# A change to a kernel

A Trainium2 kernel in Tile. Each change is traced through the code before it is run; then its result is given, and at the end why.

## The inputs

From the reference program:

~~~python
kernel_name = 'mk_decoder_preln_d2_seqx_r4_d5b6ad'
~~~

The reference program's inputs, by name, type and shape:

~~~text
x: float32 [4, 512, 256]
ctx_512: float32 [4, 1024, 128]
L0_attn_Wq: float32 [256, 256]
L0_attn_bq: float32 [256]
L0_attn_Wk: float32 [256, 256]
L0_attn_bk: float32 [256]
L0_attn_Wv: float32 [256, 256]
L0_attn_bv: float32 [256]
L0_xattn_Wk: float32 [256, 256]
L0_xattn_bk: float32 [256]
L0_xattn_Wq: float32 [256, 256]
L0_xattn_bq: float32 [256]
L0_xattn_Wv: float32 [256, 256]
L0_xattn_bv: float32 [256]
L0_xattn_Wck: float32 [128, 256]
L0_xattn_bck: float32 [256]
L0_xattn_Wcq: float32 [256, 256]
L0_xattn_bcq: float32 [256]
L0_xattn_Wcv: float32 [128, 256]
L0_xattn_bcv: float32 [256]
L0_xattn_Wp: float32 [256, 256]
L0_xattn_bp: float32 [256]
L0_ffn_weight: float32 [256, 256]
L0_ffn_bias: float32 [256]
L1_attn_W_qkv: float32 [256, 768]
L1_attn_b_qkv: float32 [768]
L1_attn_W_out: float32 [256, 256]
L1_attn_b_out: float32 [256]
L1_attn_w_sur: float32 [256]
L1_attn_b_sur: float32 []
L1_attn_threshold: float32 []
L1_xattn_ln1_g: float32 [256]
L1_xattn_ln1_b: float32 [256]
L1_xattn_ln2_g: float32 [256]
L1_xattn_ln2_b: float32 [256]
L1_xattn_a1_wq: float32 [16, 256, 32]
L1_xattn_a1_wk: float32 [16, 256, 32]
L1_xattn_a1_wv: float32 [16, 256, 32]
L1_xattn_a1_li1_w: float32 [512, 256]
L1_xattn_a1_li1_b: float32 [256]
L1_xattn_a1_lnx_g: float32 [256]
L1_xattn_a1_lnx_b: float32 [256]
L1_xattn_a1_lny_g: float32 [256]
L1_xattn_a1_lny_b: float32 [256]
L1_xattn_a1_ln3_g: float32 [256]
L1_xattn_a1_ln3_b: float32 [256]
L1_xattn_a1_li2_w: float32 [256, 1024]
L1_xattn_a1_li2_b: float32 [1024]
L1_xattn_a1_li3_w: float32 [1024, 256]
L1_xattn_a1_li3_b: float32 [256]
L1_xattn_a2_wq: float32 [16, 256, 32]
L1_xattn_a2_wk: float32 [16, 128, 32]
L1_xattn_a2_wv: float32 [16, 128, 32]
L1_xattn_a2_li1_w: float32 [512, 256]
L1_xattn_a2_li1_b: float32 [256]
L1_xattn_a2_lnx_g: float32 [256]
L1_xattn_a2_lnx_b: float32 [256]
L1_xattn_a2_lny_g: float32 [128]
L1_xattn_a2_lny_b: float32 [128]
L1_xattn_a2_ln3_g: float32 [256]
L1_xattn_a2_ln3_b: float32 [256]
L1_xattn_a2_li2_w: float32 [256, 1024]
L1_xattn_a2_li2_b: float32 [1024]
L1_xattn_a2_li3_w: float32 [1024, 256]
L1_xattn_a2_li3_b: float32 [256]
L1_ffn_Wg: float32 [256, 8]
L1_ffn_bg: float32 [8]
L1_ffn_W1: float32 [8, 256, 1024]
L1_ffn_b1: float32 [8, 1024]
L1_ffn_W2: float32 [8, 1024, 256]
L1_ffn_b2: float32 [8, 256]
~~~

## The kernel

This version passes the check below. Parts that the changes do not touch are left out, as marked.

~~~python
from contextlib import ExitStack
import numpy as np
import concourse.bass as bass
import concourse.tile as tile
from concourse import mybir
from concourse._compat import with_exitstack
from concourse.masks import make_identity
F32 = mybir.dt.float32
I32 = mybir.dt.int32
AF = mybir.ActivationFunctionType
ALU = mybir.AluOpType
AX = mybir.AxisListType
ACT = mybir.EngineType.Activation
P = 128
B, T, C = 4, 512, 256
TC, CC = 1024, 128
NT = T // P
NCT = TC // P
NTILE = B * NT
NEG = -1.0e30
@with_exitstack
def decoder_kernel(ctx: ExitStack, tc: tile.TileContext, a: dict, out: bass.AP):
    nc = tc.nc
    V, G, S, PE = nc.vector, nc.gpsimd, nc.scalar, nc.tensor
    def ts(i, n=P):
        return slice(i * n, (i + 1) * n)
    def mid_bc(ap, n):
        return ap.unsqueeze(1).to_broadcast([ap.shape[0], n, ap.shape[1]])
    def last_bc(ap, n):
        return ap.unsqueeze(len(ap.shape)).to_broadcast([*ap.shape, n])
    def pool(stack, name, bufs):
        return stack.enter_context(tc.tile_pool(name=name, bufs=bufs, reuse_waits="tile"))
    const = pool(ctx, "const", 1)
    small = pool(ctx, "small", 4)
    zpool = pool(ctx, "z", 2)
    psum = ctx.enter_context(tc.tile_pool(name="psum", bufs=2, space=bass.MemoryType.PSUM))
    def ps_sc():
        return psum.tile([P, 2, 512], F32, name="ps_sc", tag="sc")
    def ps_acc():
        return psum.tile([P, 512], F32, name="ps_acc", tag="acc")
    def ps_m():
        return psum.tile([P, 512], F32, name="ps_m", tag="m")
    x = const.tile([P, NTILE, C], F32, name="x", tag="x")
    for b in range(B):
        nc.sync.dma_start(x[:, ts(b, NT), :], a["x"][b].rearrange("(t p) c -> p t c", p=P))
    ident = const.tile([P, P], F32, name="ident", tag="ident")
    make_identity(nc, ident)
    def causal(name, sign):
        t = const.tile([P, P], F32, name=name, tag=name)
        G.memset(t, 0.0)
        G.affine_select(
            out=t, in_=t, pattern=[[-sign, P]], compare_op=ALU.is_ge, fill=NEG, base=0, channel_multiplier=sign
        )
        return t
    cmask, cmaskT = causal("cmask", 1), causal("cmaskT", -1)
    def block_first(hs):
        t = const.tile([P, P], F32, name=f"blk{hs}", tag=f"blk{hs}")
        G.memset(t, 0.0)
        for j in range(P // hs):
            G.memset(t[hs * j : hs * j + 1, hs * j : hs * (j + 1)], 1.0)
        return t
    blk = {32: block_first(32), 64: block_first(64)}
    aug64 = const.tile([P, 1], F32, name="aug64", tag="aug64")
# ... lines 64 to 66 left out
    vaug64 = const.tile([P, 2, 64], F32, name="vaug64", tag="vaug64")
    G.memset(vaug64, 0.0)
    G.memset(vaug64[:, :, 0:1], 1.0)
    def load(pl, name, src, shape, tag=None, eng=None):
        t = pl.tile(shape, F32, name=name, tag=tag or name)
        (eng or nc.sync).dma_start(t, src)
        return t
    def load_bc(pl, name, n):
        t = pl.tile([P, 1, n], F32, name=name, tag=name)
        nc.sync.dma_start(t, a[name].partition_broadcast(P))
        return t.rearrange("p o n -> p (o n)")
    def rows(name):
        return a[name].rearrange("(c p) n -> p c n", p=P)
    def ln_stats(src, n):
        st = small.tile([P, n, 6], F32, name="ln_st", tag="ln_st")
        mv = small.tile([P, n, 2], F32, name="ln_mv", tag="ln_mv")
        for i in range(n):
            V.bn_stats(st[:, i, :], src[:, i, :])
            V.bn_aggr(mv[:, i, :], st[:, i, :])
        ve = small.tile([P, n], F32, name="ln_ve", tag="ln_ve")
        V.tensor_scalar_add(ve, mv[:, :, 1], 1e-5)
        r = small.tile([P, n], F32, name="ln_r", tag="ln_r")
        S.activation(r, ve, AF.Sqrt)
        V.reciprocal(r, r)
        t = small.tile([P, n], F32, name="ln_t", tag="ln_t")
        V.tensor_mul(t, r, r)
        V.tensor_mul(t, t, ve)
        V.tensor_scalar(t, t, -0.5, 1.5, ALU.mult, ALU.add)
        V.tensor_mul(r, r, t)
        return mv, r
    def ln(src, n=NT, c=C, dst=None):
        mv, r = ln_stats(src, n)
        z = zpool.tile([P, n, c], F32, name="ln_z", tag="ln_z") if dst is None else dst
        for i in range(n):
            V.tensor_scalar(z[:, i, :], src[:, i, :], mv[:, i, 0:1], r[:, i : i + 1], ALU.subtract, ALU.mult)
        return z
    def to_T(z, evac, nch=2):
        for c in range(nch):
            ps = ps_m()
            for t in range(NT):
                PE.transpose(ps[:, ts(t)], z[:, t, ts(c)], ident)
            evac(c, ps)
    def copy_T(z, dst):
        to_T(z, lambda c, ps: (S.copy if c % 2 else V.tensor_copy)(dst[:, c, :], ps))
    def add_to(dst, ps):
        V.tensor_add(dst, ps, dst)
    def attention(wk, ptp, qT, kT, v, nkt, mode, scale, hs, dst):
        nh_ = P // hs
        halves = nkt * P // 512
        mx = small.tile([P, NT, nh_, halves], F32, name="mx", tag=f"mx{hs}_{halves}")
        for qt in range(NT):
            for pr in range(nh_ // 2):
                for hf in range(halves):
                    ps = ps_sc()
                    n = (qt + 1) * P if mode == "causal" else 512
                    for jj in range(2):
                        r = ts(2 * pr + jj, hs)
                        PE.matmul(
                            ps[:, jj, 0:n], qT[r, ts(qt)], kT[r, hf * 512 : hf * 512 + n], start=True, stop=True
                        )
                    if mode == "causal":
                        V.tensor_add(ps[:, :, ts(qt)], ps[:, :, ts(qt)], mid_bc(cmask, 2))
                    V.tensor_reduce(mx[:, qt, ts(pr, 2), hf], ps[:, :, 0:n], AX.X, ALU.max)
        nm = wk.tile([P, NT, P], F32, name="nm", tag="nm")
        G.memset(nm, 0.0)
        V.tensor_reduce(
            nm.rearrange("p t (j s) -> p t j s", s=hs)[:, :, :, 0], mx, AX.X, ALU.max, negate=True
        )
        ps = ps_m()
        for qt in range(NT):
            PE.transpose(ps[:, ts(qt)], nm[:, qt, :], ident)
        qa = wk.tile([P, T], F32, name="qa", tag="qa")
        V.tensor_add(qa, ps, qT)
        acc = ps_acc()
        for kt in range(nkt):
            c0 = kt * P if mode == "causal" else 0
            last = kt == nkt - 1
            for pr in range(nh_ // 2):
# ... lines 145 to 150 left out
                pt = ptp.tile([P, 2, T], F32, name="pt", tag="pt")
                S.activation(pt[:, :, c0:], ps[:, :, c0:], AF.Exp, scale=scale)
                if mode == "anti":
                    diag = pt[:, :, ts(kt)]
                    ptm = ptp.tile([P, 2, P], F32, name="ptm", tag="ptm")
# ... lines 156 to 175 left out
        o = wk.tile([P, T], F32, name="o", tag="o")
        S.copy(o, acc)
        ps = ps_m()
        PE.matmul(ps, blk[hs], o, start=True, stop=True)
        r = wk.tile([P, T], F32, name="r", tag="r")
        V.reciprocal(r, ps)
        G.tensor_mul(dst, o, r)
    def proj_T(dst, w, src, cols, nch, bias=None):
        for h in range(src.shape[-1] // 512):
            ps = ps_m()
            for c in range(nch):
                PE.matmul(ps, w[:, c, cols], src[:, c, ts(h, 512)], start=c == 0, stop=c == nch - 1)
            if bias is None:
                S.copy(dst[:, ts(h, 512)], ps)
            else:
                S.activation(dst[:, ts(h, 512)], ps, AF.Identity, bias=bias)
    def proj_v(dst, w, src, cols, nch, bias):
        for h in range(src.shape[-1] // 512):
            ps = ps_m()
            for t in range(4):
                for c in range(nch):
                    PE.matmul(
                        ps[:, ts(t)], src[:, c, ts(4 * h + t)], w[:, c, cols], start=c == 0, stop=c == nch - 1
                    )
            V.tensor_add(dst[:, ts(h, 4), :], ps.rearrange("p (t n) -> p t n", n=P), mid_bc(bias, 4))
    def l0_attn(w1, bc1):
        with ExitStack() as st:
            wk = pool(st, "l1", 2)
            for b in range(B):
                xb = x[:, ts(b, NT), :]
                hT = wk.tile([P, 2, T], F32, name="hT", tag="hT")
                copy_T(ln(xb), hT)
                qkT = wk.tile([P, 4, T], F32, name="qkT", tag="qkT")
                k3 = wk.tile([P, NT, C], F32, name="k3", tag="k3")
                for t in range(NT):
                    ps = ps_acc()
                    for c in range(2):
                        PE.matmul(ps, hT[:, c, ts(t)], w1[:, c, 0:512], start=c == 0, stop=c == 1)
                    qk = wk.tile([P, 2, C], F32, name="qk", tag="qk")
                    V.tensor_add(qk, ps.rearrange("p (h n) -> p h n", n=C), bc1[:, 0:512].rearrange("p (h n) -> p h n", n=C))
                    nmx = small.tile([P, 2], F32, name="nmx", tag="nmx")
                    V.tensor_reduce(nmx, qk, AX.X, ALU.max, negate=True)
                    sm = small.tile([P, 2], F32, name="sm", tag="sm")
                    for h in range(2):
                        S.activation(qk[:, h, :], qk[:, h, :], AF.Exp, bias=nmx[:, h : h + 1], accum_out=sm[:, h : h + 1])
                    V.reciprocal(sm, sm)
                    for h in range(2):
                        V.tensor_scalar_mul(qk[:, h, :], qk[:, h, :], sm[:, h : h + 1])
                    ps = ps_m()
                    for c in range(2):
                        PE.matmul(ps[:, 0:C], hT[:, c, ts(t)], w1[:, c, 512:768], start=c == 0, stop=c == 1)
                    vb = wk.tile([P, C], F32, name="vb", tag="vb")
                    V.tensor_add(vb, ps[:, 0:C], bc1[:, 512:768])
                    G.tensor_mul(k3[:, t, :], vb, qk[:, 1, :])
                    ps = ps_m()
                    for h in range(2):
                        for c in range(2):
                            PE.transpose(ps[:, ts(2 * h + c)], qk[:, h, ts(c)], ident)
                    S.copy(qkT[:, :, ts(t)], ps.rearrange("p (h n) -> p h n", n=P))
                klT = wk.tile([P, 2, 64], F32, name="klT", tag="klT")
                for c in range(2):
                    V.tensor_reduce(
                        klT[:, c, :], qkT[:, 2 + c, :].rearrange("p (l s) -> p l s", s=8), AX.X, ALU.add
                    )
                V.tensor_scalar_mul(klT, klT, 0.125)
                ps = ps_m()
                for t in range(NT):
                    for c in range(2):
                        PE.matmul(ps[:, ts(t, 64)], qkT[:, 2 + c, ts(t)], klT[:, c, :], start=c == 0, stop=c == 1)
                k2 = wk.tile([P, NT, 64], F32, name="k2", tag="k2")
                V.tensor_copy(k2, ps[:, 0:256].rearrange("p (t n) -> p t n", n=64))
                ps = ps_m()
                for t in range(NT):
                    PE.matmul(ps[0:64, 0:C], k2[:, t, :], k3[:, t, :], start=t == 0, stop=t == NT - 1)
                md = wk.tile([64, C], F32, name="md", tag="md")
                V.tensor_copy(md, ps[0:64, 0:C])
                ps = ps_m()
                for c in range(2):
                    PE.matmul(ps[0:64, :], klT[:, c, :], qkT[:, c, :], start=c == 0, stop=c == 1)
                k1 = wk.tile([64, T], F32, name="k1", tag="k1")
                S.copy(k1, ps[0:64, :])
                for t in range(NT):
                    ps = ps_m()
                    PE.matmul(ps[:, 0:C], k1[:, ts(t)], md, start=True, stop=True)
                    add_to(xb[:, t, :], ps[:, 0:C])
    def context_T(ctxT, cnT, pvc):
        with ExitStack() as st:
            cp = pool(st, "ctx", 2)
            for b in range(B):
                for h in range(2):
                    ct = cp.tile([P, NT, CC], F32, name="ct", tag="ct")
                    nc.sync.dma_start(ct, a["ctx"][b, ts(h, 512), :].rearrange("(t p) c -> p t c", p=P))
                    raw, nrm = ctxT[:, b, 0, ts(h, 512)], cnT[:, b, 0, ts(h, 512)]
                    to_T(ct, lambda c, ps: S.copy(raw, ps), nch=1)
                    to_T(
                        ln(ct, c=CC),
                        lambda c, ps: V.tensor_scalar(nrm, ps, pvc[:, 0:1], pvc[:, 1:2], ALU.mult, ALU.add),
                        nch=1,
                    )
    def l0_xattn(w, wc, wp, bq, bc2, ctxT):
        with ExitStack() as st:
            wk = pool(st, "l2", 2)
            ptp = pool(st, "l2p", 3)
            yp = pool(st, "l2y", 1)
            for b in range(B):
                xb = x[:, ts(b, NT), :]
                cb = ctxT[:, b, :, :]
                hT = wk.tile([P, 2, T], F32, name="hT", tag="hT")
                copy_T(ln(xb), hT)
                G.tensor_add(xb, xb, mid_bc(bc2[:, 1024:1280], NT))
                yT = yp.tile([P, 4, T], F32, name="yT", tag="yT")
                for g in range(4):
                    cols = ts(g)
                    qT = wk.tile([P, T], F32, name="qT", tag="qT")
                    kT = wk.tile([P, T], F32, name="kT", tag="kT")
                    v = wk.tile([P, NT, P], F32, name="v", tag="v")
                    proj_T(qT, w["q"], hT, cols, 2, bq[:, g : g + 1])
                    proj_T(kT, w["k"], hT, cols, 2, bq[:, 4 + g : 5 + g])
                    proj_v(v, w["v"], hT, cols, 2, bc2[:, g * P : (g + 1) * P])
                    qcT = wk.tile([P, T], F32, name="qcT", tag="qcT")
                    kcT = wk.tile([P, TC], F32, name="kcT", tag="kcT")
                    vc = wk.tile([P, NCT, P], F32, name="vc", tag="vc")
                    proj_T(qcT, w["cq"], hT, cols, 2, bq[:, 8 + g : 9 + g])
                    proj_T(kcT, wc["ck"], cb, cols, 1, bq[:, 12 + g : 13 + g])
                    proj_v(vc, wc["cv"], cb, cols, 1, bc2[:, 512 + g * P : 512 + (g + 1) * P])
                    yc = wk.tile([P, T], F32, name="yc", tag="yc")
                    attention(wk, ptp, qT, kT, v, NT, "causal", 0.25, 32, yT[:, g, :])
                    attention(wk, ptp, qcT, kcT, vc, NCT, "full", 0.25, 32, yc)
                    G.tensor_add(yT[:, g, :], yT[:, g, :], yc)
                for t in range(NT):
                    ps = ps_m()
                    for g in range(4):
                        PE.matmul(ps[:, 0:C], yT[:, g, ts(t)], wp[:, g, :], start=g == 0, stop=g == 3)
                    add_to(xb[:, t, :], ps[:, 0:C])
    def quantise(wk, z, n, name):
        nb = n * 8
        zb = z.rearrange("p t (k s) -> p (t k) s", s=32)
        def big(nm):
            return wk.tile([P, nb, 32], F32, name=nm, tag=f"{name}_{nm}")
        sc = wk.tile([P, nb], F32, name="sc", tag=f"{name}_sc")
        V.tensor_reduce(sc, zb, AX.X, ALU.max, apply_absolute_value=True)
        V.tensor_scalar(sc, sc, 1.0 / 7.5, 1e-30, ALU.mult, ALU.max)
        rs = wk.tile([P, nb], F32, name="rs", tag=f"{name}_rs")
        V.reciprocal(rs, sc)
        v = big("v")
        V.tensor_mul(v, zb, last_bc(rs, 32))
        V.tensor_scalar(v, v, -7.5, 7.5, ALU.max, ALU.min)
        s = big("s")
        t = big("t")
        G.tensor_mul(t, v, v)
        V.tensor_scalar(s, t, 4.0, 1.0, ALU.is_ge, ALU.add)
        V.tensor_scalar(t, t, 16.0, 2.0, ALU.is_ge, ALU.mult)
        G.tensor_add(s, s, t)
        V.tensor_scalar_mul(t, s, 1.5 * 2.0**20)
        r = big("r")
        G.tensor_add(r, v, t)
        G.tensor_sub(r, r, t)
        G.tensor_sub(v, r, v)
        V.scalar_tensor_tensor(t, s, 0.0625, v, ALU.mult, ALU.is_le)
        V.scalar_tensor_tensor(t, t, 0.125, s, ALU.mult, ALU.mult)
        G.tensor_sub(r, r, t)
        G.tensor_mul(r, r, last_bc(sc, 32))
        return r.rearrange("p (t k) s -> p t (k s)", k=8)
    def l0_ffn(wn, bc3):
        with ExitStack() as st:
            wk = pool(st, "l3", 2)
            one = pool(st, "l3w", 1)
            wd = quantise(one, wn, 2, "w")
            wT = one.tile([P, 2, C], F32, name="wT", tag="wT")
            for c in range(2):
                ps = ps_m()
                for o in range(2):
                    PE.transpose(ps[:, ts(o)], wd[:, o, ts(c)], ident)
                V.tensor_copy(wT[:, c, :], ps[:, 0:C])
            for b in range(B):
                xb = x[:, ts(b, NT), :]
                xd = quantise(wk, ln(xb), NT, "x")
                hT = wk.tile([P, 2, T], F32, name="hT", tag="hT")
                copy_T(xd, hT)
                G.tensor_add(xb, xb, mid_bc(bc3, NT))
                for t in range(NT):
                    ps = ps_m()
                    for c in range(2):
                        PE.matmul(ps[:, 0:C], hT[:, c, ts(t)], wT[:, c, :], start=c == 0, stop=c == 1)
                    add_to(xb[:, t, :], ps[:, 0:C])
    def l1_attn(wqkv, wo, bc4):
        with ExitStack() as st:
# ... lines 363 to 365 left out
            bpos = one.tile([P, 1], F32, name="bpos", tag="bpos")
            bneg = one.tile([P, 1], F32, name="bneg", tag="bneg")
            hb = one.tile([P, 1], F32, name="hb", tag="hb")
# ... lines 369 to 371 left out
            thr = bc4[:, 1281:1282]
            def horner(dst, m, coef):
                V.tensor_scalar_mul(dst, m, coef[0])
                for c in coef[1:]:
                    V.scalar_tensor_tensor(dst, dst, c, m, ALU.add, ALU.mult)
                V.tensor_scalar_add(dst, dst, 1.0)
            def stage_qkv(b):
                xb = x[:, ts(b, NT), :]
                z = ln(xb)
                hT = wk.tile([P, 2, T], F32, name="hT", tag="hT")
                copy_T(z, hT)
                G.tensor_add(xb, xb, mid_bc(bc4[:, 768:1024], NT))
                spk = wk.tile([P, NT], F32, name="spk", tag="spk")
# ... lines 385 to 389 left out
                qk = one.tile([P, NT, 32, 16], F32, name="qk", tag="qk")
                v = wk.tile([P, NT, C], F32, name="v", tag="v")
                mk = wk.tile([P, NT, 32], F32, name="mk", tag="mk")
                for t in range(NT):
# ... lines 394 to 402 left out
                    sq = one.tile([P, 32, 16], F32, name="sq", tag="sq")
# ... lines 404 to 407 left out
                def sm_tile(nm):
                    return one.tile([P, NT * 32], F32, name=nm, tag=nm)
# ... lines 410 to 424 left out
                mi = wk.tile([P, NT * 32], I32, name="mi", tag="mi")
# ... lines 426 to 435 left out
                qT = one.tile([P, 4, T], F32, name="qT4", tag="qT4")
                kT = one.tile([P, 4, T], F32, name="kT4", tag="kT4")
                for t in range(NT):
                    hy = one.tile([P, 32, 32], F32, name="hy", tag="hy")
# ... lines 440 to 449 left out
            def stage_dist(u, qt, hh):
                n = (qt + 1) * P
                s = wk.tile([P, 8, T], F32, name="s", tag="s")
                for gg in range(2):
                    g = 2 * hh + gg
                    for pr in range(2):
# ... lines 456 to 459 left out
                        mh = wk.tile([P, 2, T], F32, name="mh", tag="mh")
                        V.tensor_scalar_max(mh[:, :, 0:n], ps[:, :, 0:n], 0.5 + 2.0**-24)
                        sp = wk.tile([P, 2, T], F32, name="sp", tag="sp")
# ... lines 463 to 467 left out
            def stage_out(u, qt, hh, s, y):
# ... lines 469 to 477 left out
                lm = small.tile([P, 8], F32, name="lm", tag="lm")
# ... lines 479 to 481 left out
                sm = small.tile([P, 8], F32, name="sm8", tag="sm8")
# ... lines 483 to 488 left out
                for gg in range(2):
                    pt = one.tile([P, NT, 4, P], F32, name="ptT", tag="ptT")
# ... lines 491 to 506 left out
                if hh == 1:
# ... lines 508 to 511 left out
                    yT = wk.tile([P, 2, P], F32, name="yT", tag="yT")
# ... lines 513 to 517 left out
            with tc.manual_schedule(engines={ACT}):
                pending = None
                for b in range(B):
# ... lines 521 to 524 left out
                    for qt in range(NT):
                        y = wk.tile([P, 16, 16], F32, name="y", tag="y")
# ... lines 527 to 531 left out
                stage_out(*pending)
    def affine(dst, src, g, b):
        G.tensor_mul(dst, src, mid_bc(g, NT))
        G.tensor_add(dst, dst, mid_bc(b, NT))
    def l1_xattn(cnT):
        with ExitStack() as st:
# ... lines 538 to 543 left out
            def weights(pfx, nk):
                w = {}
                w["q"] = load(one, "wq", rows(f"{pfx}_wq"), [P, 2, 1024], eng=nc.sync)
                w["k"] = load(one, "wk", rows(f"{pfx}_wk"), [P, nk, 1024], tag="wk", eng=nc.sync)
                w["v"] = load(one, "wv", rows(f"{pfx}_wv"), [P, nk, 1024], tag="wv", eng=nc.sync)
                w["li1"] = load(one, "li1", rows(f"{pfx}_li1"), [P, 8, C], eng=nc.sync)
                w["li2"] = load(one, "li2", rows(f"{pfx}_li2"), [P, 2, 1024], eng=nc.sync)
                w["li3"] = load(one, "li3", rows(f"{pfx}_li3"), [P, 8, C], eng=nc.sync)
                return w
            def mha(w, pv, x1, b, cross, bl1, bl3):
                xnT = wk.tile([P, 2, T], F32, name="xnT", tag="xnT")
                ynT = None if cross else xp.tile([P, 2, T], F32, name="ynT", tag="ynT")
                def evac(c, ps):
                    V.tensor_scalar(xnT[:, c, :], ps, pv[:, c : c + 1], pv[:, 2 + c : 3 + c], ALU.mult, ALU.add)
                    if not cross:
                        V.tensor_scalar(ynT[:, c, :], ps, pv[:, 4 + c : 5 + c], pv[:, 6 + c : 7 + c], ALU.mult, ALU.add)
                to_T(ln(x1), evac)
                kv, nkc, nkt = (cnT[:, b, :, :], 1, NCT) if cross else (ynT, 2, NT)
                yT = xp.tile([P, 8, T], F32, name="yT5", tag="wide")
                for g in range(8):
                    qT = wk.tile([P, T], F32, name="qT", tag="qT")
                    kT = wk.tile([P, nkt * P], F32, name="kT", tag="kT")
                    v = wk.tile([P, nkt, P], F32, name="v", tag="v")
# ... lines 567 to 570 left out
                xo = xp.tile([P, NT, C], F32, name="xo", tag="xo")
# ... lines 572 to 577 left out
                nT = wk.tile([P, 2, T], F32, name="nT", tag="xnT")
                def evac3(c, ps):
                    V.tensor_scalar(nT[:, c, :], ps, pv[:, 8 + c : 9 + c], pv[:, 10 + c : 11 + c], ALU.mult, ALU.add)
# ... lines 581 to 583 left out
                hT = xp.tile([P, 8, T], F32, name="hT5", tag="wide")
# ... lines 585 to 594 left out
            x1 = xp.tile([P, NTILE, C], F32, name="x1", tag="x1")
# ... lines 596 to 607 left out
    def l1_ffn():
        with ExitStack() as st:
# ... lines 610 to 616 left out
            iw = one.tile([P, 8], F32, name="iw", tag="iw")
            for e in range(8):
                G.memset(iw[:, e : e + 1], float(8 - e))
            hT = one.tile([P, B, 2, T], F32, name="hT6", tag="hT6")
            cw = one.tile([P, NTILE, 8], F32, name="cw", tag="cw")
            def gate(b):
# ... lines 623 to 628 left out
                def t8(nm):
                    return small.tile([P, NT, 8], F32, name=nm, tag=nm)
                def t1(nm):
                    return small.tile([P, NT], F32, name=nm, tag=nm)
# ... lines 633 to 641 left out
                def top(m, o):
                    V.tensor_reduce(m, p, AX.X, ALU.max)
                    V.tensor_tensor(o, p, last_bc(m, 8), ALU.is_equal)
                    V.tensor_mul(o, o, mid_bc(iw, NT))
                    V.tensor_reduce(mc, o, AX.X, ALU.max)
                    V.tensor_tensor(o, o, last_bc(mc, 8), ALU.is_equal)
# ... lines 648 to 659 left out
                for t in range(NT):
                    PE.transpose(ps[0:8, ts(t)], cw[:, b * NT + t, :], ident)
                cT = small.tile([8, T], F32, name="cT", tag="cT")
                V.tensor_copy(cT, ps[0:8, :])
                for t in range(NT):
                    ps = ps_m()
                    PE.matmul(ps[:, 0:C], cT[:, ts(t)], b2, start=True, stop=True)
                    add_to(xb[:, t, :], ps[:, 0:C])
            for e in range(8):
                w1 = load(wp, "w1", a["w1"][e].rearrange("(c p) n -> p c n", p=P), [P, 2, 1024])
                w2 = load(wp, "w2", a["w2"][e].rearrange("(c p) n -> p c n", p=P), [P, 8, C])
                for b in range(B):
                    if e == 0:
                        gate(b)
                    hid = hp.tile([P, 8, T], F32, name="hid", tag="hid")
                    for f in range(8):
                        ps = ps_acc()
                        for c in range(2):
                            PE.matmul(ps, w1[:, c, ts(f)], hT[:, b, c, :], start=c == 0, stop=c == 1)
                        S.activation(hid[:, f, :], ps, AF.Gelu_apprx_tanh, bias=b1[:, e * 8 + f : e * 8 + f + 1])
                    for t in range(NT):
                        i = b * NT + t
                        ps = ps_m()
                        for f in range(8):
                            PE.matmul(ps[:, 0:C], hid[:, f, ts(t)], w2[:, f, :], start=f == 0, stop=f == 7)
                        V.scalar_tensor_tensor(
                            x[:, i, :], ps[:, 0:C], cw[:, i, e : e + 1], x[:, i, :], ALU.mult, ALU.add
                        )
                        if e == 7:
                            nc.sync.dma_start(out[b, ts(t), :], x[:, i, :])
    late = pool(ctx, "late", 1)
    cnT = late.tile([P, B, 1, TC], F32, name="cnT", tag="cnT")
    pvc = load(const, "pvc", a["pvc"], [P, 2])
    with ExitStack() as mid:
        mp = pool(mid, "mid", 1)
        with ExitStack() as early:
            wp = pool(early, "early", 1)
            w1 = load(wp, "w1", rows("l0_w"), [P, 2, 768])
            bc1 = load_bc(wp, "bc1", 768)
            w = {n: load(wp, f"w2{n}", rows(f"l0x_{n}"), [P, 2, 512], eng=nc.scalar) for n in ("q", "k", "v", "cq")}
            wc = {n: load(wp, f"w2{n}", rows(f"l0x_{n}"), [P, 1, 512], eng=nc.scalar) for n in ("ck", "cv")}
            wo0 = load(wp, "w2p", rows("l0x_p"), [P, 4, C], eng=nc.scalar)
            bq = load(wp, "bq", a["bq"], [P, 16], eng=nc.scalar)
            bc2 = load_bc(wp, "bc2", 1280)
            wn = load(mp, "w3", rows("l0f_w"), [P, 2, C])
            bc3 = load_bc(mp, "bc3", C)
            wqkv = load(mp, "w4", rows("l1_wqkv"), [P, 2, 768])
            wo1 = load(mp, "w4o", rows("l1_wo"), [P, 2, C])
            bc4 = load_bc(mp, "bc4", 1282)
            ctxT = wp.tile([P, B, 1, TC], F32, name="ctxT", tag="ctxT")
            l0_attn(w1, bc1)
            context_T(ctxT, cnT, pvc)
            l0_xattn(w, wc, wo0, bq, bc2, ctxT)
        l0_ffn(wn, bc3)
        l1_attn(wqkv, wo1, bc4)
    l1_xattn(cnT)
    l1_ffn()
def _cols(w, heads, block):
    n = w.shape[0]
    w = w.reshape(n, heads, -1)
    o = np.zeros((n, heads, block), w.dtype)
    o[:, :, 1 : 1 + w.shape[2]] = w
    return o.reshape(n, heads * block)
def _rows(w, heads, block):
    return np.ascontiguousarray(_cols(np.ascontiguousarray(w.T), heads, block).T)
def _bias(b, heads, block, first):
    o = _cols(b[None, :], heads, block).reshape(heads, block)
    o[:, 0] = first
    return o.reshape(-1)
def _per_partition(v):
    return v.reshape(-1, P).T
def _arrays(i):
    i = {k: np.asarray(v) for k, v in i.items()}
    d = {"x": i["x"], "ctx": i["ctx_512"]}
    d["l0_w"] = np.concatenate([i[f"L0_attn_W{n}"] for n in "qkv"], 1)
    d["bc1"] = np.concatenate([i[f"L0_attn_b{n}"] for n in "qkv"])
    for n in ("q", "k", "v", "cq", "ck", "cv"):
        d[f"l0x_{n}"] = _cols(i[f"L0_xattn_W{n}"], 16, 32)
    d["l0x_p"] = _rows(i["L0_xattn_Wp"], 16, 32)
    d["bq"] = np.concatenate(
        [_per_partition(_bias(i[f"L0_xattn_b{n}"], 16, 32, f)) for n, f in (("q", 0), ("k", 1), ("cq", 0), ("ck", 1))], 1
    )
    d["bc2"] = np.concatenate([_bias(i[f"L0_xattn_b{n}"], 16, 32, 1) for n in ("v", "cv")] + [i["L0_xattn_bp"]])
    d["l0f_w"], d["bc3"] = i["L0_ffn_weight"], i["L0_ffn_bias"]
    d["l1_wqkv"], d["l1_wo"] = i["L1_attn_W_qkv"], i["L1_attn_W_out"]
    d["bc4"] = np.concatenate(
        [i[f"L1_attn_{n}"].reshape(-1) for n in ("b_qkv", "b_out", "w_sur", "b_sur", "threshold")]
    )
    pv = []
    for p in ("a1", "a2"):
        for n in ("wq", "wk", "wv"):
            w = i[f"L1_xattn_{p}_{n}"]
            d[f"{p}_{n}"] = _cols(np.ascontiguousarray(w.transpose(1, 0, 2)).reshape(w.shape[1], -1), 16, 64)
        d[f"{p}_li1"] = _rows(i[f"L1_xattn_{p}_li1_w"], 16, 64)
        d[f"{p}_li2"], d[f"{p}_li3"] = i[f"L1_xattn_{p}_li2_w"], i[f"L1_xattn_{p}_li3_w"]
        for n in ("lnx_g", "lnx_b", "lny_g", "lny_b", "ln3_g", "ln3_b", "li2_b"):
            v = _per_partition(i[f"L1_xattn_{p}_{n}"])
            if n.startswith("lny") and v.shape[1] == 1:
                v = np.concatenate([v, v], 1)
            pv.append(v)
    d["pv5"] = np.concatenate([*pv, np.zeros((P, 4), np.float32)], 1)
    d["pvc"] = np.concatenate([_per_partition(i[f"L1_xattn_a2_lny_{n}"]) for n in "gb"], 1)
    names = ["ln1_g", "ln1_b", "ln2_g", "ln2_b", "a1_li1_b", "a1_li3_b", "a2_li1_b", "a2_li3_b"]
    d["bc5"] = np.concatenate([i[f"L1_xattn_{n}"] for n in names])
    d["wg"], d["bg"] = i["L1_ffn_Wg"], i["L1_ffn_bg"]
    d["w1"], d["w2"], d["b2"] = i["L1_ffn_W1"], i["L1_ffn_W2"], i["L1_ffn_b2"]
    d["b1"] = _per_partition(i["L1_ffn_b1"].reshape(-1))
    for n in ("bc1", "bc2", "bc3", "bc4", "bc5", "bg"):
        d[n] = d[n].reshape(1, -1)
    return {k: np.ascontiguousarray(v) for k, v in d.items()}
def kernel(**inputs):
    import concourse.bacc as bacc
    from concourse.bass_utils import run_bass_kernel_spmd
    nc = bacc.Bacc("TRN2", target_bir_lowering=False, num_devices=1)
    arrays = {f"in_{k}": v for k, v in _arrays(inputs).items()}
    args = {
        k[3:]: nc.dram_tensor(k, v.shape, mybir.dt.from_np(v.dtype), kind="ExternalInput").ap() for k, v in arrays.items()
    }
    out = nc.dram_tensor("out_0", (B, T, C), F32, kind="ExternalOutput").ap()
# ... lines 779 to 783 left out
~~~

## The check

Each version is built for the chip and then run in the instruction-level simulator with its race detector on. The run must end, and the outputs must be finite and agree with the reference within bounds. A version can fail by a data race, a semaphore race, a deadlock, NaN or inf, wrong values, a read of memory that it has not written, or a refusal by the build. The simulator fills memory that was never written with NaN and refuses most reads of bytes that still belong to an earlier tile. Tile gives a tile its slot at its first write; tiles of one tag take their slots in the order in which the code first writes them, while other ready work may be reordered; a deadlock over slots is found when the kernel is built.

## Change 1, to the kernel above

~~~diff
--- before.py
+++ after.py
@@ -1,4 +1,6 @@
+from collections import deque
 from contextlib import ExitStack
+from types import SimpleNamespace
 import numpy as np
 import concourse.bass as bass
 import concourse.tile as tile
@@ -33,13 +35,22 @@
     const = pool(ctx, "const", 1)
     small = pool(ctx, "small", 4)
     zpool = pool(ctx, "z", 2)
-    psum = ctx.enter_context(tc.tile_pool(name="psum", bufs=2, space=bass.MemoryType.PSUM))
+    banks = {}
+    def psum_pairs(stack):
+        banks["p"] = stack.enter_context(tc.tile_pool(name="psum", bufs=2, space=bass.MemoryType.PSUM))
+    def psum_ring(stack):
+        banks["s"] = stack.enter_context(tc.tile_pool(name="ring", bufs=7, space=bass.MemoryType.PSUM))
+        banks["a"] = stack.enter_context(tc.tile_pool(name="gather", bufs=1, space=bass.MemoryType.PSUM))
     def ps_sc():
-        return psum.tile([P, 2, 512], F32, name="ps_sc", tag="sc")
+        return banks["p"].tile([P, 2, 512], F32, name="ps_sc", tag="sc")
     def ps_acc():
-        return psum.tile([P, 512], F32, name="ps_acc", tag="acc")
+        return banks["p"].tile([P, 512], F32, name="ps_acc", tag="acc")
     def ps_m():
-        return psum.tile([P, 512], F32, name="ps_m", tag="m")
+        return banks["p"].tile([P, 512], F32, name="ps_m", tag="m")
+    def ring():
+        return banks["s"].tile([P, 512], F32, name="ps_s", tag="s")
+    def gather():
+        return banks["a"].tile([P, 512], F32, name="ps_g", tag="g")
     x = const.tile([P, NTILE, C], F32, name="x", tag="x")
     for b in range(B):
         nc.sync.dma_start(x[:, ts(b, NT), :], a["x"][b].rearrange("(t p) c -> p t c", p=P))
@@ -100,6 +111,25 @@
         for i in range(n):
             V.tensor_scalar(z[:, i, :], src[:, i, :], mv[:, i, 0:1], r[:, i : i + 1], ALU.subtract, ALU.mult)
         return z
+    mhalf = const.tile([P, NT], F32, name="mhalf", tag="mhalf")
+    G.memset(mhalf, -0.5)
+    def ln_pow(src, n, c, z):
+        st = small.tile([P, n, 6], F32, name="ln_st", tag="ln_st")
+        mv = small.tile([P, n, 2], F32, name="ln_mv", tag="ln_mv")
+        for i in range(n):
+            V.bn_stats(st[:, i, :], src[:, i, :])
+            V.bn_aggr(mv[:, i, :], st[:, i, :])
+        ve = small.tile([P, n], F32, name="ln_ve", tag="ln_ve")
+        V.tensor_scalar_add(ve, mv[:, :, 1], 1e-5)
+        r = small.tile([P, n], F32, name="ln_r", tag="ln_r")
+        G.tensor_tensor(r, ve, mhalf[:, 0:n], ALU.pow)
+        t = small.tile([P, n], F32, name="ln_t", tag="ln_t")
+        V.tensor_mul(t, r, r)
+        V.tensor_mul(t, t, ve)
+        V.tensor_scalar(t, t, -0.5, 1.5, ALU.mult, ALU.add)
+        V.tensor_mul(r, r, t)
+        for i in range(n):
+            V.tensor_scalar(z[:, i, :], src[:, i, :], mv[:, i, 0:1], r[:, i : i + 1], ALU.subtract, ALU.mult)
     def to_T(z, evac, nch=2):
         for c in range(nch):
             ps = ps_m()
@@ -272,41 +302,243 @@
                         lambda c, ps: V.tensor_scalar(nrm, ps, pvc[:, 0:1], pvc[:, 1:2], ALU.mult, ALU.add),
                         nch=1,
                     )
+    class Stream:
+        def __init__(self, jobs, lead, ptp, wk, one, qap, nms):
+            self.jobs, self.lead, self.ptp, self.wk, self.one, self.qap, self.nms = jobs, lead, ptp, wk, one, qap, nms
+            self.later = {}
+            self.t = 0
+        def after(self, steps, fn):
+            self.later.setdefault(self.t + steps, []).append(fn)
+        def d_tile(self, u, i, j):
+            if u.causal:
+                qt, hf = NT - 1 - i, 0
+                n = (qt + 1) * P
+            else:
+                qt, hf, n = i // u.halves, i % u.halves, 512
+            r = ts(j, 32)
+            ps = ring()
+            PE.matmul(ps[:, 0:n], u.qT[r, ts(qt)], u.kT[r, hf * 512 : hf * 512 + n], start=True, stop=True)
+            m = u.mx[:, qt, j, hf : hf + 1]
+            if u.causal:
+                junk = self.one.tile([P, T], F32, name="junk", tag="junk")
+                V.tensor_tensor_reduce(junk[:, 0:n], ps[:, 0:n], self.dmask[:, T - n : T], 1.0, NEG, ALU.add, ALU.max, m)
+            else:
+                V.tensor_reduce(m, ps[:, 0:n], AX.X, ALU.max)
+        def a_tile(self, u, i, j):
+            r = ts(j, 32)
+            c0 = i * P if u.causal else 0
+            ps = ring()
+            PE.matmul(ps[:, c0:], u.kT[r, ts(i)], u.qa[r, c0:], start=True, stop=True)
+            S.activation(u.pt[:, j, c0:], ps[:, c0:], AF.Exp, scale=u.scale)
+        def begin(self, u):
+            u.mx = small.tile([P, NT, 4, u.halves], F32, name="mx", tag=f"mx{u.halves}")
+        def maxima(self, u):
+            nm = self.nms[u.n % len(self.nms)]
+            nv = nm.rearrange("p t (j s) -> p t j s", s=32)[:, :, :, 0]
+            V.tensor_reduce(nv, u.mx, AX.X, ALU.max, negate=True)
+            def place():
+                ps = ring()
+                for qt in range(NT):
+                    PE.transpose(ps[:, ts(qt)], nm[:, qt, :], ident)
+                u.qa = self.qap.tile([P, T], F32, name="qa", tag="qa")
+                V.tensor_add(u.qa, ps, u.qT)
+            self.after(1, place)
+        def outputs(self, u, i, pt, acc):
+            c0 = i * P if u.causal else 0
+            for j in range(4):
+                PE.matmul(acc[ts(j, 32), c0:], u.v(i, j), pt[:, j, c0:], start=i == 0, stop=i == u.nkt - 1)
+            if i == u.nkt - 1:
+                o = self.wk.tile([P, T], F32, name="o", tag="o")
+                S.copy(o, acc)
+                self.after(1, lambda: u.done(o))
+        def run(self):
+            d_items, a_items = [], []
+            for n, u in enumerate(self.jobs):
+                u.n = n
+                u.first_d = len(d_items)
+                d_items += [(u, i) for i in range(NT * u.halves)]
+                a_items += [(u, i) for i in range(u.nkt)]
+            work = deque()
+            for u in self.jobs:
+                work += [(u.first_d + last, u.first_d + early, f) for early, last, f in u.prep]
+            work = deque(sorted(work, key=lambda e: e[0]))
+            acc = None
+            prev = None
+            steps = len(a_items) + self.lead
+            for t in range(steps + 2):
+                self.t = t
+                forced = False
+                while work and work[0][0] <= t:
+                    work.popleft()[2]()
+                    forced = True
+                d = d_items[t] if t < len(d_items) else None
+                a = a_items[t - self.lead] if 0 <= t - self.lead < len(a_items) else None
+                if d and d[1] == 0:
+                    self.begin(d[0])
+                if a:
+                    a[0].pt = self.ptp.tile([P, 4, T], F32, name="pt", tag="pt")
+                    pt = a[0].pt
+                for half in range(2):
+                    for k in range(2):
+                        if d:
+                            self.d_tile(*d, 2 * half + k)
+                        if a:
+                            self.a_tile(*a, 2 * (1 - half) + k)
+                    if half == 0:
+                        if prev:
+                            u, i, p = prev
+                            if i == 0:
+                                acc = gather()
+                            self.outputs(u, i, p, acc)
+                            prev = None
+                if a:
+                    u, i = a
+                    if u.causal:
+                        dg = pt[:, :, ts(i)]
+                        G.affine_select(
+                            out=dg, in_=dg, pattern=[[0, 4], [1, P]], compare_op=ALU.is_ge, fill=0.0, base=0,
+                            channel_multiplier=-1,
+                        )
+                    prev = (u, i, pt)
+                if d and d[1] == NT * d[0].halves - 1:
+                    self.maxima(d[0])
+                if t in self.later:
+                    for f in self.later.pop(t):
+                        f()
+                if not forced and work and work[0][1] <= t:
+                    work.popleft()[2]()
+            while self.later:
+                self.t = min(self.later)
+                for f in self.later.pop(self.t):
+                    f()
     def l0_xattn(w, wc, wp, bq, bc2, ctxT):
         with ExitStack() as st:
+            psum_ring(st)
             wk = pool(st, "l2", 2)
-            ptp = pool(st, "l2p", 3)
-            yp = pool(st, "l2y", 1)
+            kcp = pool(st, "l2kc", 3)
+            ksp = pool(st, "l2ks", 5)
+            qp = pool(st, "l2q", 3)
+            qap = pool(st, "l2qa", 4)
+            ptp = pool(st, "l2p", 2)
+            one = pool(st, "l2y", 1)
+            nms = [one.tile([P, NT, P], F32, name=f"nm{i}", tag=f"nm{i}") for i in range(2)]
+            vs = one.tile([P, NT, 512], F32, name="vs", tag="vs")
+            vcs = one.tile([P, NCT, 512], F32, name="vc", tag="vc")
+            for m in nms:
+                G.memset(m, 0.0)
+            for v in (vcs, vs):
+                G.memset(v, 0.0)
+                G.memset(v.rearrange("p t (h s) -> p t h s", s=32)[:, :, :, 0:1], 1.0)
+            bv, bcv, bp = bc2[:, 0:256], bc2[:, 256:512], bc2[:, 512:768]
+            dmask = one.tile([P, T], F32, name="dmask", tag="dmask")
+            G.memset(dmask[:, 0 : T - P], 0.0)
+            V.tensor_copy(dmask[:, T - P :], cmask)
+            jobs = []
+            def batch(b):
+                xb = x[:, ts(b, NT), :]
+                cb = ctxT[:, b, 0, :]
+                e = SimpleNamespace()
+                def norm():
+                    e.z = zpool.tile([P, NT, C], F32, name="ln_z", tag="ln_z")
+                    ln_pow(xb, NT, C, e.z)
+                    e.hT = wk.tile([P, 2, T], F32, name="hT", tag="hT")
+                    e.y = wk.tile([P, NT, C], F32, name="y", tag="y")
+                def flip(c):
+                    ps = ring()
+                    for t in range(NT):
+                        PE.transpose(ps[:, ts(t)], e.z[:, t, ts(c)], ident)
+                    (S.copy if c else V.tensor_copy)(e.hT[:, c, :], ps)
+                    if c:
+                        G.tensor_add(xb, xb, mid_bc(bp, NT))
+                def feats(u, nm, wt, src, cols, nch, bias, h, n):
+                    if h == 0:
+                        pl = qp if nm == "qT" else kcp if n == TC else ksp
+                        setattr(u, nm, pl.tile([P, n], F32, name=nm, tag=nm))
+                    ps = ring()
+                    for c in range(nch):
+                        PE.matmul(ps, wt[:, c, cols], src()[:, c, ts(h, 512)], start=c == 0, stop=c == nch - 1)
+                    S.activation(getattr(u, nm)[:, ts(h, 512)], ps, AF.Identity, bias=bias)
+                def values(dst, wt, src, nch, bias, t2):
+                    ps = ring()
+                    for t in range(2):
+                        for c in range(nch):
+                            PE.matmul(
+                                ps[:, ts(t, 256)], src()[:, c, ts(2 * t2 + t)], wt[:, c, :], start=c == 0,
+                                stop=c == nch - 1,
+                            )
+                    V.tensor_add(
+                        dst[:, ts(t2, 2), :].rearrange("p t (h s) -> p t h s", s=32)[:, :, :, 1:17],
+                        ps.rearrange("p (t h d) -> p t h d", t=2, d=16),
+                        bias.rearrange("p (h d) -> p h d", d=16).unsqueeze(1).to_broadcast([P, 2, 16, 16]),
+                    )
+                ysum = []
+                def finish(g, cross, o):
+                    ps = ring()
+                    for qt in range(NT):
+                        PE.transpose(ps[:, ts(qt)], o[:, ts(qt)], ident)
+                    pv = ps.rearrange("p (t j s) -> p t j s", t=NT, s=32)
+                    rs = small.tile([P, NT, 4], F32, name="rs", tag="rs")
+                    V.reciprocal(rs, pv[:, :, :, 0])
+                    yg = e.y[:, :, ts(g, 64)].rearrange("p t (j d) -> p t j d", d=16)
+                    if cross:
+                        V.tensor_mul(yg, pv[:, :, :, 1:17], last_bc(rs, 16))
+                        return
+                    y2 = one.tile([P, NT, 4, 16], F32, name="y2", tag="y2")
+                    V.tensor_mul(y2, pv[:, :, :, 1:17], last_bc(rs, 16))
+                    G.tensor_add(yg, yg, y2)
+                    if g == 3:
+                        s.after(2, lambda: project(0))
+                        s.after(3, lambda: project(1))
+                        for t in range(NT):
+                            s.after(5 + t, lambda t=t: project(2 + t))
+                def project(k):
+                    ps = ring()
+                    if k < 2:
+                        if k == 0:
+                            e.yT = one.tile([P, 2, T], F32, name="yT", tag="yT")
+                        for t in range(NT):
+                            PE.transpose(ps[:, ts(t)], e.y[:, t, ts(k)], ident)
+                        (S.copy if k else V.tensor_copy)(e.yT[:, k, :], ps)
+                    else:
+                        t = k - 2
+                        for c in range(2):
+                            PE.matmul(ps[:, 0:C], e.yT[:, c, ts(t)], wp[:, c, :], start=c == 0, stop=c == 1)
+                        add_to(xb[:, t, :], ps[:, 0:C])
+                hT = lambda: e.hT
+                ct = lambda: cb.unsqueeze(1)
+                for cross in (True, False):
+                    for g in range(4):
+                        u = SimpleNamespace(prep=[], causal=not cross, halves=2 if cross else 1, scale=0.25)
+                        u.nkt = NCT if cross else NT
+                        vt = vcs if cross else vs
+                        u.v = lambda i, j, vt=vt, g=g: vt[:, i, g * P + 32 * j : g * P + 32 * (j + 1)]
+                        u.done = lambda o, g=g, cross=cross: finish(g, cross, o)
+                        add = lambda early, last, f, u=u: u.prep.append((early, last, f))
+                        cols = ts(g)
+                        if cross:
+                            if g == 0:
+                                add(-14, -9, norm)
+                                add(-12, -7, lambda: flip(0))
+                                add(-11, -6, lambda: flip(1))
+                            for h in range(2):
+                                add(-5, -3, lambda u=u, h=h, g=g, cols=cols: feats(u, "kT", wc["ck"], ct, cols, 1, bq[:, 12 + g : 13 + g], h, TC))
+                            add(-5, -2, lambda u=u, g=g, cols=cols: feats(u, "qT", w["cq"], hT, cols, 2, bq[:, 8 + g : 9 + g], 0, T))
+                            if g == 0:
+                                for t2 in range(4):
+                                    add(-3, 5 + t2, lambda t2=t2, vt=vt: values(vt, wc["cv"], ct, 1, bcv, t2))
+                        else:
+                            add(-5, -3, lambda u=u, g=g, cols=cols: feats(u, "kT", w["k"], hT, cols, 2, bq[:, 4 + g : 5 + g], 0, T))
+                            add(-5, -2, lambda u=u, g=g, cols=cols: feats(u, "qT", w["q"], hT, cols, 2, bq[:, g : g + 1], 0, T))
+                            if g == 0:
+                                for t2 in range(2):
+                                    add(-16, 6 + t2, lambda t2=t2, vt=vt: values(vt, w["v"], hT, 2, bv, t2))
+                        jobs.append(u)
             for b in range(B):
-                xb = x[:, ts(b, NT), :]
-                cb = ctxT[:, b, :, :]
-                hT = wk.tile([P, 2, T], F32, name="hT", tag="hT")
-                copy_T(ln(xb), hT)
-                G.tensor_add(xb, xb, mid_bc(bc2[:, 1024:1280], NT))
-                yT = yp.tile([P, 4, T], F32, name="yT", tag="yT")
-                for g in range(4):
-                    cols = ts(g)
-                    qT = wk.tile([P, T], F32, name="qT", tag="qT")
-                    kT = wk.tile([P, T], F32, name="kT", tag="kT")
-                    v = wk.tile([P, NT, P], F32, name="v", tag="v")
-                    proj_T(qT, w["q"], hT, cols, 2, bq[:, g : g + 1])
-                    proj_T(kT, w["k"], hT, cols, 2, bq[:, 4 + g : 5 + g])
-                    proj_v(v, w["v"], hT, cols, 2, bc2[:, g * P : (g + 1) * P])
-                    qcT = wk.tile([P, T], F32, name="qcT", tag="qcT")
-                    kcT = wk.tile([P, TC], F32, name="kcT", tag="kcT")
-                    vc = wk.tile([P, NCT, P], F32, name="vc", tag="vc")
-                    proj_T(qcT, w["cq"], hT, cols, 2, bq[:, 8 + g : 9 + g])
-                    proj_T(kcT, wc["ck"], cb, cols, 1, bq[:, 12 + g : 13 + g])
-                    proj_v(vc, wc["cv"], cb, cols, 1, bc2[:, 512 + g * P : 512 + (g + 1) * P])
-                    yc = wk.tile([P, T], F32, name="yc", tag="yc")
-                    attention(wk, ptp, qT, kT, v, NT, "causal", 0.25, 32, yT[:, g, :])
-                    attention(wk, ptp, qcT, kcT, vc, NCT, "full", 0.25, 32, yc)
-                    G.tensor_add(yT[:, g, :], yT[:, g, :], yc)
-                for t in range(NT):
-                    ps = ps_m()
-                    for g in range(4):
-                        PE.matmul(ps[:, 0:C], yT[:, g, ts(t)], wp[:, g, :], start=g == 0, stop=g == 3)
-                    add_to(xb[:, t, :], ps[:, 0:C])
+                batch(b)
+            s = Stream(jobs, 10, ptp, wk, one, qap, nms)
+            s.dmask = dmask
+            with tc.manual_schedule():
+                s.run()
     def quantise(wk, z, n, name):
         nb = n * 8
         zb = z.rearrange("p t (k s) -> p (t k) s", s=32)
@@ -694,22 +926,29 @@
         mp = pool(mid, "mid", 1)
         with ExitStack() as early:
             wp = pool(early, "early", 1)
-            w1 = load(wp, "w1", rows("l0_w"), [P, 2, 768])
-            bc1 = load_bc(wp, "bc1", 768)
-            w = {n: load(wp, f"w2{n}", rows(f"l0x_{n}"), [P, 2, 512], eng=nc.scalar) for n in ("q", "k", "v", "cq")}
-            wc = {n: load(wp, f"w2{n}", rows(f"l0x_{n}"), [P, 1, 512], eng=nc.scalar) for n in ("ck", "cv")}
-            wo0 = load(wp, "w2p", rows("l0x_p"), [P, 4, C], eng=nc.scalar)
+            first = ExitStack()
+            ctxT = wp.tile([P, B, 1, TC], F32, name="ctxT", tag="ctxT")
+            fp = pool(first, "first", 1)
+            w1 = load(fp, "w1", rows("l0_w"), [P, 2, 768])
+            bc1 = load_bc(fp, "bc1", 768)
+            w = {n: load(wp, f"w2{n}", rows(f"l0x_{n}"), [P, 2, 512], eng=nc.scalar) for n in ("q", "k", "cq")}
+            w["v"] = load(wp, "w2v", rows("l0x_v"), [P, 2, C], eng=nc.scalar)
+            wc = {n: load(wp, f"w2{n}", rows(f"l0x_{n}"), [P, 1, m], eng=nc.scalar) for n, m in (("ck", 512), ("cv", C))}
+            wo0 = load(wp, "w2p", rows("l0x_p"), [P, 2, C], eng=nc.scalar)
             bq = load(wp, "bq", a["bq"], [P, 16], eng=nc.scalar)
-            bc2 = load_bc(wp, "bc2", 1280)
+            bc2 = load_bc(wp, "bc2", 768)
             wn = load(mp, "w3", rows("l0f_w"), [P, 2, C])
             bc3 = load_bc(mp, "bc3", C)
-            wqkv = load(mp, "w4", rows("l1_wqkv"), [P, 2, 768])
-            wo1 = load(mp, "w4o", rows("l1_wo"), [P, 2, C])
-            bc4 = load_bc(mp, "bc4", 1282)
-            ctxT = wp.tile([P, B, 1, TC], F32, name="ctxT", tag="ctxT")
-            l0_attn(w1, bc1)
-            context_T(ctxT, cnT, pvc)
+            with first as st:
+                psum_pairs(st)
+                l0_attn(w1, bc1)
+                context_T(ctxT, cnT, pvc)
             l0_xattn(w, wc, wo0, bq, bc2, ctxT)
+        psum_pairs(ctx)
+        mp = pool(mid, "mid2", 1)
+        wqkv = load(mp, "w4", rows("l1_wqkv"), [P, 2, 768])
+        wo1 = load(mp, "w4o", rows("l1_wo"), [P, 2, C])
+        bc4 = load_bc(mp, "bc4", 1282)
         l0_ffn(wn, bc3)
         l1_attn(wqkv, wo1, bc4)
     l1_xattn(cnT)
@@ -733,13 +972,14 @@
     d = {"x": i["x"], "ctx": i["ctx_512"]}
     d["l0_w"] = np.concatenate([i[f"L0_attn_W{n}"] for n in "qkv"], 1)
     d["bc1"] = np.concatenate([i[f"L0_attn_b{n}"] for n in "qkv"])
-    for n in ("q", "k", "v", "cq", "ck", "cv"):
+    for n in ("q", "k", "cq", "ck"):
         d[f"l0x_{n}"] = _cols(i[f"L0_xattn_W{n}"], 16, 32)
-    d["l0x_p"] = _rows(i["L0_xattn_Wp"], 16, 32)
+    for n in ("v", "cv", "p"):
+        d[f"l0x_{n}"] = i[f"L0_xattn_W{n}"]
     d["bq"] = np.concatenate(
         [_per_partition(_bias(i[f"L0_xattn_b{n}"], 16, 32, f)) for n, f in (("q", 0), ("k", 1), ("cq", 0), ("ck", 1))], 1
     )
-    d["bc2"] = np.concatenate([_bias(i[f"L0_xattn_b{n}"], 16, 32, 1) for n in ("v", "cv")] + [i["L0_xattn_bp"]])
+    d["bc2"] = np.concatenate([i[f"L0_xattn_b{n}"] for n in ("v", "cv", "p")])
     d["l0f_w"], d["bc3"] = i["L0_ffn_weight"], i["L0_ffn_bias"]
     d["l1_wqkv"], d["l1_wo"] = i["L1_attn_W_qkv"], i["L1_attn_W_out"]
     d["bc4"] = np.concatenate(
~~~

### Trace

**1. Hunks, in order.**
- Imports: `deque` and `SimpleNamespace`.
- PSUM: one pool of pairs becomes `psum_pairs` (sc, acc, m) or `psum_ring` (ring bufs 7, gather bufs 1), reached through `banks`.
- `mhalf` [P,4] in const, and `ln_pow`, which uses `pow` on GpSimd.
- Class `Stream`: score maxima (`d_tile`), exponentials (`a_tile`), maxima, outputs, and the step loop.
- `l0_xattn` rewritten: pools l2, l2kc 3, l2ks 5, l2q 3, l2qa 4, l2p 2, l2y 1, with unpadded V and output weights.
- Driver: `first` stack, pool `mid2`, and three loads moved later.
- Host: `v`, `cv` and `p` unpadded, `bc2` 768 long.

**2. PSUM banks.** The pairs take 2·2 + 2 + 2 = 8 banks and the ring takes 7 + 1 = 8. Do both live at once? `with first as st:` closes the pairs before `psum_ring(st)`, and the ring closes with `l0_xattn` before `psum_pairs(ctx)`. That last pool is opened on `ctx` while `mid` is open, so it outlives `mid` and `mid2`. Those are SBUF pools, and within each memory the closing order is still last in, first out. Whether the builder demands one common order is not printed. All `ps_m` users run while `banks["p"]` is live.

**3. Step numbers.** Per batch, d items number 4·8 + 4·4 = 48 and a items 4·8 + 4·4 = 48. An a item runs 10 steps after its d item and `outputs` one step later. Cross units start at 0, 8, 16, 24, causal ones at 32, 36, 40, 44, and the next batch at 48.

**4. Is `qa` written before `a_tile`?** A cross unit f calls `maxima` at f+7 and `place` at f+8, with first use at f+10. A causal unit has f+3, f+4 and f+10. `qT` row 32j is 0 and `kT` row 32j is 1 from `_bias(..., f)`, so the product is score minus maximum. `nm` was zeroed by `G.memset(m, 0.0)`, and only columns 32j are rewritten. Ordered.

**5. Slot rotation in program order.**
- `kcT`: earliest write f−5, last read f+17. The third-next unit writes at f+24−5 = f+19, so 3 slots hold.
- Short `kT`: f−5 to f+13. The fifth-next writes at f+15, so 5 slots hold.
- `qT`: the causal unit's last read is f+4 and the third-next writes at f+7. At the boundary, unit 40 writes at 35 or later over unit 24, done at 32.
- `qa`: the fourth-next causal unit writes at f+20 against a last read at f+13. Around 40 three are live.
- `pt`: step t−1's tile is read in step t, and step t+1 takes its slot. Two are enough.
- `junk`, `yT` and `y2` have one slot each, with every last reader before the next writer in the text. `y` and `hT` have two and alternate by batch.

No tile waits on a reader placed later, so no cycle appears.

**6. Shared `vs` and `vcs`.** Could the next batch overwrite values still wanted? `vcs` in batch b is last read at 10+31+1 = 42. The next write is at 48−3 = 45 or later and forced by 53 to 56, while the first read is at 59. `vs` is last read at 10+47+1 = 58, which is 10 in the next batch; its write is no earlier than 16 and forced by 38 and 39, first read at 43. Both windows close correctly.

**7. Work queue.** The sort is stable on the deadline. At t=0 the forced entries are norm (−9), flips (−7, −6), kT twice (−3), qT (−2), in dependency order. For batch 1: norm 39, flips 41 and 42, kT 45, qT 46. Feature jobs have deadlines f−3 and f−2, ahead of d at f. `e`, `g`, `h`, `t2` and `vt` are bound by call or default. `s` in `finish` is assigned before `run`.

**8. Matmul groups.** In `outputs`, four groups write quadrants j of one bank with `start=i == 0`. Zero regions are per bank and quadrant, so they stay apart. At i=0, c0=0 covers all columns. Different column tiles may share a bank; row tiles of `d_tile` and `a_tile` each have their own ring tile, so the hazard of two row tiles in one bank does not arise. `values` puts two finished groups in one bank one after the other; a later `first_mm` clears bits, not data, as the Trainium skill's PSUM page states.

**9. Causal mask.** For n=(qt+1)·128, `dmask[:, T-n:T]` ends with `cmask` on the diagonal block; n=128 gives only `cmask`, n=512 the whole. Both are written before the run. `tensor_tensor_reduce` has one PSUM and one SBUF input; its initial value −1e30 is neutral for max. On the exponent side, `affine_select` keeps −p+q ≥ 0, query not before key, on an SBUF tile, so GpSimd is legal. Unmasked entries reach Exp first: overflow needs a score over 350 above the row's maximum, since scale is 0.25. Sixteen-wide heads on normalised data make that unlikely, though the weights are not printed. Columns below c0 of `pt` are neither written nor read.

**10. `finish` and `project`.** Row 32j of `o` holds the denominator, from the ones column, rows 1 to 16 the values, the rest zero. After transposing, `pv[:, :, :, 0]` is [P,4,4] and `yg` is [P,4,4,16] at column 64g+16j+d, the unpadded head order, matching `wp` [P,2,256]. Cross units write `yg` before causal ones add. The last causal `done` is at 59, the transposes at 61 and 62, projections at 64 to 67. At the end the final outputs run at 202, `done` at 203, and the `while self.later` loop drains the rest.

**11. SBUF space in `l0_xattn`.** Bytes per partition:
- const 16384+512+1024+1024+512+96 = 19552; z 8192; late 16384; mid 3072.
- early: ctxT 16384, q/k/cq 12288, v 2048, ck 2048, cv 1024, p 2048, bq 64, bc2 3072 = 38976.
- l2 20480; kc 12288; ks 10240; q 6144; qa 8192; pt 16384.
- l2y: nm 4096, vs 8192, vc 16384, dmask 2048, junk 2048, y2 1024, yT 4096 = 37888. These l2 pools sum to 111616.

Together 197792. The limit is about 212,800, leaving about 15,000 for `small`, or about 3,750 per buffer. Printed tags (cT 2048, the rest about 700) come near 2750; part of `gate`'s tags are left out, at 128 or 32 bytes each. About 1000 bytes remain for them, room for roughly five `t8` and a dozen `t1`. Probably fits, but the total cannot be formed.

**12. New operands.** `G.tensor_tensor(r, ve, mhalf, ALU.pow)` has SBUF operands only. The Trainium skill does not say whether GpSimd takes `pow`. The Newton step after it corrects a small error. `tc.manual_schedule()` covers every engine here; textual order is a valid order by steps 4 to 7. `mid2` loads precede their readers `l1_attn`.

**13. Weighing.** No printed line gives a wrong index, stale slot or unordered access. The riskiest access is the rewriting of `vcs` between batches, closed by `add(-3, 5 + t2, ...)` against the last read at 42. Remaining risks are a build refusal over space or `pow`. A pass is forecast.

Verdict before the run: it passes the check (chance of passing: 77 in 100).

### Result

The version passed the check. It also gave the right result on a Trainium2 chip.

## Why change 1 passed

A near version deadlocked:

~~~text
DeadlockException: Deadlock detected!
Tile kT_1504 (needed by I-1507, InstActivation from kernel.py::456) is waiting for a slot of tag 'kT' (without tag= or offset=, a tile's tag is its name) of pool 'l2kc' (bufs=3); all of that tag's slots are held by kT_1267, kT_1324, kT_1405.
Tile ps_s_1547 (needed by I-1548, InstMatmult from kernel.py::320) is waiting for a slot of tag 's' of pool 'ring' (bufs=7); all of that tag's slots are held by ps_s_1505, ps_s_1512, ps_s_1518, ps_s_1528, ps_s_1534, ps_s_1537, ps_s_1544.
If the tiles on a line above must be live at the same time, raise bufs= for their tag or give some of them another tag.
  line 1015, in kernel: with tile.TileContext(nc) as tc:
~~~

From that version to this one:

~~~diff
--- before.py
+++ after.py
@@ -359,6 +359,8 @@
                 d_items += [(u, i) for i in range(NT * u.halves)]
                 a_items += [(u, i) for i in range(u.nkt)]
-            work = sorted(((u.first_d + dl, n, k, f) for n, u in enumerate(self.jobs) for k, (dl, f) in enumerate(u.prep)), key=lambda e: e[:3])
-            work = deque(work)
+            work = deque()
+            for u in self.jobs:
+                work += [(u.first_d + last, u.first_d + early, f) for early, last, f in u.prep]
+            work = deque(sorted(work, key=lambda e: e[0]))
             acc = None
             prev = None
@@ -366,6 +368,8 @@
             for t in range(steps + 2):
                 self.t = t
+                forced = False
                 while work and work[0][0] <= t:
-                    work.popleft()[3]()
+                    work.popleft()[2]()
+                    forced = True
                 d = d_items[t] if t < len(d_items) else None
                 a = a_items[t - self.lead] if 0 <= t - self.lead < len(a_items) else None
@@ -402,6 +406,6 @@
                     for f in self.later.pop(t):
                         f()
-                elif work and work[0][0] <= t + 64:
-                    work.popleft()[3]()
+                if not forced and work and work[0][1] <= t:
+                    work.popleft()[2]()
             while self.later:
                 self.t = min(self.later)
@@ -510,23 +514,23 @@
                         u.v = lambda i, j, vt=vt, g=g: vt[:, i, g * P + 32 * j : g * P + 32 * (j + 1)]
                         u.done = lambda o, g=g, cross=cross: finish(g, cross, o)
-                        add = lambda dl, f, u=u: u.prep.append((dl, f))
+                        add = lambda early, last, f, u=u: u.prep.append((early, last, f))
                         cols = ts(g)
                         if cross:
+                            if g == 0:
+                                add(-14, -9, norm)
+                                add(-12, -7, lambda: flip(0))
+                                add(-11, -6, lambda: flip(1))
                             for h in range(2):
-                                add(-2 - (g == 0), lambda u=u, h=h, g=g, cols=cols: feats(u, "kT", wc["ck"], ct, cols, 1, bq[:, 12 + g : 13 + g], h, TC))
-                            if g == 0:
-                                add(-8, norm)
-                                add(-6, lambda: flip(0))
-                                add(-5, lambda: flip(1))
-                            add(-1, lambda u=u, g=g, cols=cols: feats(u, "qT", w["cq"], hT, cols, 2, bq[:, 8 + g : 9 + g], 0, T))
+                                add(-5, -3, lambda u=u, h=h, g=g, cols=cols: feats(u, "kT", wc["ck"], ct, cols, 1, bq[:, 12 + g : 13 + g], h, TC))
+                            add(-5, -2, lambda u=u, g=g, cols=cols: feats(u, "qT", w["cq"], hT, cols, 2, bq[:, 8 + g : 9 + g], 0, T))
                             if g == 0:
                                 for t2 in range(4):
-                                    add(5 + t2, lambda t2=t2, vt=vt: values(vt, wc["cv"], ct, 1, bcv, t2))
+                                    add(-3, 5 + t2, lambda t2=t2, vt=vt: values(vt, wc["cv"], ct, 1, bcv, t2))
                         else:
-                            add(-2, lambda u=u, g=g, cols=cols: feats(u, "kT", w["k"], hT, cols, 2, bq[:, 4 + g : 5 + g], 0, T))
-                            add(-1, lambda u=u, g=g, cols=cols: feats(u, "qT", w["q"], hT, cols, 2, bq[:, g : g + 1], 0, T))
+                            add(-5, -3, lambda u=u, g=g, cols=cols: feats(u, "kT", w["k"], hT, cols, 2, bq[:, 4 + g : 5 + g], 0, T))
+                            add(-5, -2, lambda u=u, g=g, cols=cols: feats(u, "qT", w["q"], hT, cols, 2, bq[:, g : g + 1], 0, T))
                             if g == 0:
                                 for t2 in range(2):
-                                    add(6 + t2, lambda t2=t2, vt=vt: values(vt, w["v"], hT, 2, bv, t2))
+                                    add(-16, 6 + t2, lambda t2=t2, vt=vt: values(vt, w["v"], hT, 2, bv, t2))
                         jobs.append(u)
             for b in range(B):
~~~

The easiest place to break is slot reuse under `tc.manual_schedule()`. The engines keep the written order, so a tile's first write that is placed before the last read of the tile whose slot it takes can close a cycle of waits. Placing the write after that read avoids it.

In pool `l2kc` (3 slots) a cross unit starting at f reads `kT` until f+17, in `a_tile`. The cross unit three later starts at f+24 at the nearest (unit 24 after unit 0; after the other cross units it is f+40). At f+24 it may be prepared no sooner than the end of step f+19, because `if not forced and work and work[0][1] <= t` tests its `early` of -5.

The near version had no such bound. `elif work and work[0][0] <= t + 64` ran a job up to 64 steps ahead of its deadline, on every step with nothing due in `later`. Its message fits. `kT_1504`, needed by activation I-1507, waits while `kT_1267`, `kT_1324` and `kT_1405` hold all three slots. Likely their remaining readers are score matmuls whose exponentials stand behind I-1507 on the scalar engine. The tensor engine then runs on until the ring's 7 tiles are all held and I-1548 waits for `ps_s_1547`. The exact readers are not named.

The `early` field and the `forced` flag replace that lookahead. Jobs are still sorted by deadline, though most of the `norm`, `flip` and feature deadlines also move one step earlier.

The trace in hindsight. The forecast was right. Step 5 decided it: write at f−5 of the third-next unit against the read at f+17. Two of its counts are false. "The fifth-next writes at f+15": a batch has only four causal units (32, 36, 40, 44, then 80, 84), so it writes at f+47 at the earliest. "the fourth-next causal unit writes at f+20": unit 32's fourth-next is cross unit 48, whose `place` runs at 56, f+24. Both margins are wider than claimed. Its f+19 for `kcT` holds only for the first cross unit of a batch; for the other three the third-next write is at f+35 or later. Step 5 never counted the ring's seven slots separately. The result settles the doubts over `pow`, pool closing order and space; step 11's `small` total rested partly on left-out lines of `gate`.

To carry over. When a hand-ordered schedule prefetches tiles into a rotating pool, compare the earliest step at which each job may run, not only its deadline, with the last read of the tile `bufs` allocations back.
